# A change to a kernel

A Trainium2 kernel in Tile for eight cores. Each change is traced through the code before it is run; then its result is given, and at the end why.

## The kernel

This version passes the check below. Parts that the changes do not touch are left out, as marked.

~~~python
import concourse.bass as bass
import concourse.tile as tile
from concourse import mybir
ALL = ("core_a", "core_b", "hbm")
BF = mybir.dt.bfloat16
F32 = mybir.dt.float32
U32 = mybir.dt.uint32
AF = mybir.ActivationFunctionType
OP = mybir.AluOpType
GROUPS = [list(range(8))]
def input_shard_spec():
    return {
        "L0_attn_dt_bias": (ALL,),
        "L0_attn_A_log": (ALL,),
        "L0_attn_D": (ALL,),
        "L0_attn_norm_w": (ALL,),
        "L0_attn_out_proj_w": (None, ALL),
    }
def kernel(tc: tile.TileContext, ins: dict, outs: list) -> None:
    nc = tc.nc
    out = outs[0]
    x_in = ins["L0_attn_hidden_states"]
    W = ins["L0_attn_in_proj_w"]
    conv_w = ins["L0_attn_conv_w"]
    conv_b = ins["L0_attn_conv_b"]
    V, S, G, T, Y = nc.vector, nc.scalar, nc.gpsimd, nc.tensor, nc.sync
    EPS = 1e-5
    PE_CONV = {(0, 6), (0, 7), (0, 8), (0, 9), (1, 7), (1, 8), (1, 9)}
    ET = mybir.EngineType
    RS512 = 512.0 ** -0.5
    with (
        tc.sbuf_pool(name="const", bufs=1) as cp,
        tc.sbuf_pool(name="work", bufs=2) as wp,
# ... lines 34 to 38 left out
    ):
        pid = Y.partition_id()
        xt = [cp.tile([128, 4, 512], BF, name=f"xt{b}") for b in range(2)]
        def load_x(b, t0, n):
            S.dma_start(
                out=xt[b][:, t0 : t0 + n, :],
                in_=x_in[b, 128 * t0 : 128 * (t0 + n), :].rearrange("(t p) f -> p t f", p=128),
            )
        alog_bf = cp.tile([128, 16], BF, name="alog_bf")
        dtb_bf = cp.tile([128, 16], BF, name="dtb_bf")
        load_x(0, 0, 2)
        load_x(0, 2, 2)
        load_x(1, 0, 2)
        load_x(1, 2, 2)
        WTdt = cp.tile([128, 4, 16], BF, name="WTdt")
        WTbc = cp.tile([128, 4, 256], BF, name="WTbc")
        WTx = cp.tile([128, 4, 1024], BF, name="WTx")
        WTg = cp.tile([128, 4, 1024], BF, name="WTg")
        def load_wg(q):
            Y.dma_start_transpose(
                out=WTg[:, :, 256 * q : 256 * q + 256],
                in_=W[bass.ds(pid * 1024 + 256 * q, 256), :],
            )
        load_wg(0)
        load_wg(1)
        load_wg(2)
        load_wg(3)
        Y.dma_start(out=alog_bf[:], in_=ins["L0_attn_A_log"][:].partition_broadcast(128))
        Y.dma_start(out=dtb_bf[:], in_=ins["L0_attn_dt_bias"][:].partition_broadcast(128))
        Y.dma_start_transpose(out=WTbc[:, :, 0:128], in_=W[bass.ds(pid * 128 + 16384, 128), :])
        Y.dma_start_transpose(out=WTbc[:, :, 128:256], in_=W[bass.ds(pid * 128 + 17408, 128), :])
        Y.dma_start_transpose(out=WTdt[:], in_=W[bass.ds(pid * 16 + 18432, 16), :])
        cw_bf = cp.tile([128, 10, 4], BF, name="cw_bf")
        cb_bf = cp.tile([128, 10], BF, name="cb_bf")
        Y.dma_start(out=cw_bf[:, 8, :], in_=conv_w[bass.ds(pid * 128 + 8192, 128), 0, :])
        Y.dma_start(out=cw_bf[:, 9, :], in_=conv_w[bass.ds(pid * 128 + 9216, 128), 0, :])
        Y.dma_start(
            out=cw_bf[:, 0:8, :],
            in_=conv_w[bass.ds(pid * 1024, 1024), 0, :].rearrange("(c p) k -> p c k", p=128),
        )
        with nc.allow_non_contiguous_dma(reason="small per-channel vectors"):
            Y.dma_start(out=cb_bf[:, 8:9], in_=conv_b[bass.ds(pid * 128 + 8192, 128)].unsqueeze(1))
            Y.dma_start(out=cb_bf[:, 9:10], in_=conv_b[bass.ds(pid * 128 + 9216, 128)].unsqueeze(1))
            Y.dma_start(
                out=cb_bf[:, 0:8],
                in_=conv_b[bass.ds(pid * 1024, 1024)].rearrange("(c p) -> p c", p=128),
            )
        for q in range(4):
            Y.dma_start_transpose(
                out=WTx[:, :, 256 * q : 256 * q + 256],
                in_=W[bass.ds(pid * 1024 + (8192 + 256 * q), 256), :],
            )
        ones = cp.tile([128, 128], BF, name="ones")
        ident = cp.tile([128, 128], BF, name="ident")
        Um = cp.tile([128, 128], BF, name="Um")
        SL = cp.tile([128, 128], BF, name="SL")
        V.memset(ones[:], 1.0)
        mhalf = cp.tile([128, 4], F32, name="mhalf")
        V.memset(mhalf[:], -0.5)
        one_c = cp.tile([128, 1], F32, name="one_c")
        V.memset(one_c[:], 1.0)
        G.affine_select(out=ident[:], in_=ones[:], pattern=[[1, 128]], base=0, channel_multiplier=-1,
                        compare_op=OP.is_equal, fill=0.0)
        def rpow(dst, ms_ap, eps):
            p, n = dst.shape[0], dst.shape[1]
            tmp = wp.tile([128, 4], F32, name="rs_tmp", tag="rs_tmp")
            G.tensor_scalar(out=tmp[:p, 0:n], in0=ms_ap, scalar1=eps, scalar2=None, op0=OP.add)
            G.tensor_tensor(out=dst, in0=tmp[:p, 0:n], in1=mhalf[:p, 0:n], op=OP.pow)
        xT = [cp.tile([128, 4, 512], BF, name=f"xT{b}") for b in range(2)]
        ln_mv, ln_rs = {}, {}
        def ln_stats(b, ts):
            mv = cp.tile([128, len(ts), 2], F32, name=f"ln_mv{b}{ts[0]}")
            rs = cp.tile([128, len(ts)], F32, name=f"ln_rs{b}{ts[0]}")
            for u, t in enumerate(ts):
                st = wp.tile([128, 6], F32, name="ln_st", tag="ln_st")
                V.bn_stats(out=st[:], in_=xt[b][:, t, :])
                V.bn_aggr(out=mv[:, u, :], in_=st[:])
                ln_mv[b, t], ln_rs[b, t] = mv[:, u, :], rs[:, u : u + 1]
            rpow(rs[:], mv[:, :, 1], EPS)
        xh_t = {}
        def ln_norm(b, t):
            xh = wp.tile([128, 512], BF, name="xh", tag="xh")
            V.tensor_scalar(out=xh[:], in0=xt[b][:, t, :], scalar1=ln_mv[b, t][:, 0:1], scalar2=ln_rs[b, t],
                            op0=OP.subtract, op1=OP.mult)
            xh_t[b, t] = xh
        def ln_T(b, t, dve_evac=False):
            xh = xh_t[b, t]
            ps = psA.tile([128, 4, 128], BF, name="ps_xT", tag="A")
            for k in range(4):
                T.transpose(ps[:, k, :], xh[:, 128 * k : 128 * k + 128], ident[:])
            if dve_evac:
                V.tensor_copy(out=xT[b][:, :, 128 * t : 128 * t + 128], in_=ps[:])
            else:
                S.activation(xT[b][:, :, 128 * t : 128 * t + 128], ps[:], AF.Copy)
        cw = cp.tile([128, 10, 4], F32, name="cw")
        cb = cp.tile([128, 10], F32, name="cb")
        dtb = cp.tile([128, 16], F32, name="dtb")
        negA = cp.tile([128, 16], F32, name="negA")
        D_f = cp.tile([128, 8], F32, name="D_f")
        nw = cp.tile([128, 8], F32, name="nw")
        D_bf = cp.tile([128, 8], BF, name="D_bf")
        nw_bf = cp.tile([128, 8], BF, name="nw_bf")
        diag = {}
        for ct in range(6, 10):
            diag[ct] = cp.tile([128, 4, 128], BF, name=f"diag{ct}")
        def make_diag(ct):
            G.affine_select(out=diag[ct][:], in_=cw[:, ct, :].unsqueeze(2).to_broadcast([128, 4, 128]),
                            pattern=[[0, 4], [1, 128]], base=0, channel_multiplier=-1, compare_op=OP.is_equal, fill=0.0)
        z = w1.tile([128, 8, 16], F32, name="dt_z")
        nz = w1.tile([128, 8, 16], F32, name="dt_nz")
        dtl = w1.tile([128, 8, 16], F32, name="dt_l")
        dt = cp.tile([128, 8, 16], F32, name="dt")
        dtA = cp.tile([128, 8, 16], BF, name="dtA")
        ea = cp.tile([128, 3, 8, 16], F32, name="ea")
        wd = cp.tile([128, 8, 16], F32, name="wd")
        nUm = cp.tile([128, 128], BF, name="nUm")
        lsp = cp.tile([128, 2, 128], BF, name="lsp")
        sp = cp.tile([128, 3, 2, 128], BF, name="sp")
        rsd = w1.tile([128, 2, 128], F32, name="rsd")
        eaT = cp.tile([128, 128], BF, name="eaT")
# ... lines 159 to 161 left out
        FLOOR, BIG = -16.0, -29952.0
        dtAc = cp.tile([128, 128], BF, name="dtAc")
        Ll = cp.tile([128, 2, 8, 128], BF, name="Ll")
        Lr = cp.tile([128, 8, 4, 128], BF, name="Lr")
        hsel = cp.tile([128, 2], BF, name="hsel")
        rsel = cp.tile([128, 1], F32, name="rsel")
        def l_sel():
            idr = ident[:].rearrange("p (g r) -> p g r", r=32)
            with nc.allow_low_precision("sums of one 1 and zeros"):
                V.tensor_reduce(out=hsel[:], in_=idr[:, :, 4:10].rearrange("p g (c a) -> p c g a", c=2), op=OP.add,
                                axis=mybir.AxisListType.XY)
                V.tensor_reduce(out=rsel[:], in_=idr[:, :, 0:3], op=OP.add, axis=mybir.AxisListType.XY)
        def l_init():
            for g in range(4):
                r = slice(32 * g, 32 * g + 32)
                G.affine_select(out=Ll[r, 0, 0, :], in_=ones[r, :], pattern=[[1, 128]], base=54,
                                channel_multiplier=-6, compare_op=OP.is_ge, fill=0.0)
                G.affine_select(out=Ll[r, 0, 0, :], in_=Ll[r, 0, 0, :], pattern=[[-1, 128]], base=-49,
                                channel_multiplier=6, compare_op=OP.is_ge, fill=0.0)
                G.affine_select(out=Lr[r, 0, 0:2, :], in_=hsel[r, :].unsqueeze(2).to_broadcast([32, 2, 128]),
                                pattern=[[0, 2], [1, 128]], base=54, channel_multiplier=-6, compare_op=OP.is_ge,
                                fill=BIG)
        def l_rep1():
            V.tensor_scalar(out=Ll[:, 1, 0, :], in0=Ll[:, 0, 0, :], scalar1=rsel[:], scalar2=None, op0=OP.add)
            V.tensor_copy(out=Ll[:, 0, :, :], in_=Ll[:, 1, 0:1, :].to_broadcast([128, 8, 128]))
            V.tensor_copy(out=Ll[:, 1, 1:8, :], in_=Ll[:, 0, 1:8, :])
        def l_rep2():
            V.tensor_copy(out=Lr[:, 0, 2:4, :], in_=Lr[:, 0, 0:2, :])
            V.tensor_copy(out=Lr[:, 1:8, :, :], in_=Lr[:, 0:1, :, :].to_broadcast([128, 7, 4, 128]))
        def l_splits():
            V.tensor_copy(out=sp[:, 0, :, :], in_=psq_t[0][:, 0:2, :])
            V.tensor_tensor(out=rsd[:], in0=psq_t[0][:, 0:2, :], in1=sp[:, 0, :, :], op=OP.subtract)
            G.tensor_copy(out=sp[:, 1, :, :], in_=rsd[:])
            G.tensor_tensor(out=sp[:, 2, :, :], in0=rsd[:], in1=sp[:, 1, :, :], op=OP.subtract)
        def l_out():
            Y.dma_start(out=d_e.rearrange("t (h i) -> (t h) i", i=128), in_=eaT[:])
            Y.dma_start(out=d_c.rearrange("k p i -> p k i"), in_=sp[:, :, 0, :])
            for k in range(3):
                Y.dma_start(out=d_q[:, k, :, :].rearrange("h t j -> t h j"), in_=sp[:, k, 1, :])
        def l_in():
            for g in range(4):
                Y.dma_start(
                    out=Lr[32 * g : 32 * g + 3, 1:8, :, :].rearrange("k t h i -> k t (h i)"),
                    in_=d_c.rearrange("k (t g h) i -> g k t (h i)", g=4, h=4)[g, :, 1:8, :],
                )
                for u in range(2):
                    Y.dma_start(out=Ll[32 * g + 4 : 32 * g + 10, u, :, :].rearrange("r t j -> r (t j)"),
                                in_=d_q[4 * g + 2 * u : 4 * g + 2 * u + 2, :, :, :].rearrange("h k t j -> (h k) (t j)"))
        psq_t = {}
        def dt_mm():
            ps = psA.tile([128, 8, 16], F32, name="ps_dt", tag="A")
            for b in range(2):
                for t in range(4):
                    for k in range(4):
                        T.matmul(ps[:, 4 * b + t, :], lhsT=xT[b][:, k, 128 * t : 128 * t + 128], rhs=WTdt[:, k, :],
                                 start=(k == 0), stop=(k == 3))
            V.tensor_tensor(out=z[:], in0=ps[:], in1=dtb[:].unsqueeze(1).to_broadcast([128, 8, 16]), op=OP.add)
            V.scalar_tensor_tensor(out=nz[:], in0=z[:], scalar=-1.0, in1=z[:], op0=OP.mult, op1=OP.min)
        def dt_softplus():
            S.activation(nz[:], nz[:], AF.Exp)
            S.activation(dtl[:], nz[:], AF.Ln, bias=one_c[:])
        def dt_decay():
            V.scalar_tensor_tensor(out=dt[:], in0=z[:], scalar=0.0, in1=dtl[:], op0=OP.max, op1=OP.add)
            V.tensor_tensor(out=dtA[:], in0=dt[:], in1=negA[:].unsqueeze(1).to_broadcast([128, 8, 16]), op=OP.mult)
            V.tensor_scalar(out=nz[:], in0=dt[:], scalar1=1e-30, scalar2=None, op0=OP.max)
            S.activation(dtl[:], nz[:], AF.Ln)
            dl = dtl[:].rearrange("p a b -> p (a b)")
            G.tensor_copy(out=lsp[:, 0, :], in_=dl)
            G.tensor_tensor(out=lsp[:, 1, :], in0=dl, in1=lsp[:, 0, :], op=OP.subtract)
            V.tensor_scalar(out=dtAc[:], in0=dtA[:].rearrange("p a b -> p (a b)"), scalar1=FLOOR, scalar2=None,
                            op0=OP.max)
        def dt_cs():
            ps2 = psA.tile([128, 3, 128], F32, name="ps_cs", tag="A")
            for i, m in enumerate((Um, ones, SL)):
                T.matmul(ps2[:, i, :], lhsT=m[:], rhs=dtA[:].rearrange("p a b -> p (a b)"), start=True, stop=True)
            S.activation(ea[:].rearrange("p a b c -> p a (b c)"), ps2[:], AF.Exp)
            V.tensor_tensor(out=wd[:], in0=ea[:, 2, :, :], in1=dt[:], op=OP.mult)
            psq = psA.tile([128, 3, 128], F32, name="ps_q", tag="A")
            T.matmul(psq[:, 2, :], lhsT=dtA[:].rearrange("p a b -> p (a b)"), rhs=Um[:], start=True, stop=True)
            T.matmul(psq[:, 0, :], lhsT=dtAc[:], rhs=Um[:], start=True, stop=True)
            T.matmul(psq[:, 1, :], lhsT=dtAc[:], rhs=nUm[:], start=True, stop=False)
            T.matmul(psq[:, 1, :], lhsT=lsp[:, 0, :], rhs=ident[:], start=False, stop=False)
            T.matmul(psq[:, 1, :], lhsT=lsp[:, 1, :], rhs=ident[:], start=False, stop=True)
            S.activation(eaT[:], psq[:, 2, :], AF.Exp)
            psq_t[0] = psq
        xcm = [cp.tile([128, 10, 512], BF, name=f"xcm{b}") for b in range(2)]
        xtok = [cp.tile([128, 4, 1024], BF, name=f"xtok{b}") for b in range(2)]
        btok = [cp.tile([128, 4, 128], BF, name=f"btok{b}") for b in range(2)]
        NX = 4
        xraw = [cp.tile([128, 4 + 512], BF, name=f"xraw{i}") for i in range(NX)]
# ... lines 252 to 255 left out
        def flush(n=0):
            while len(pend) > n:
                pend.pop(0)()
        def x_done(b, ct):
            if ct < 8:
                Y.dma_start_transpose(out=xtok[b][:, :, 128 * ct : 128 * ct + 128], in_=xcm[b][:, ct, :])
            elif ct == 8:
                Y.dma_start_transpose(out=btok[b][:], in_=xcm[b][:, 8, :])
        last_taps = []
        def last_tap():
            if last_taps:
                last_taps.pop()()
        def proj_ct(b, ct, dve_first=False, dve_evac=False):
            ps = psA.tile([128, 512], F32, name="ps_x", tag="A")
            for k in range(4):
                w = WTx[:, k, 128 * ct : 128 * ct + 128] if ct < 8 else WTbc[:, k, 128 * (ct - 8) : 128 * (ct - 7)]
                T.matmul(ps[:], lhsT=w, rhs=xT[b][:, k, :], start=(k == 0), stop=(k == 3))
            if (b, ct) in PE_CONV:
                xr = xraw[cnt[0] % NX]
                cnt[0] += 1
                if dve_evac:
                    V.tensor_copy(out=xr[:, 4:], in_=ps[:])
                else:
                    S.activation(xr[:, 4:], ps[:], AF.Copy)
                def second():
                    ps2 = psA.tile([128, 512], F32, name="ps_c", tag="A")
                    for k in range(4):
                        T.matmul(ps2[:], lhsT=diag[ct][:, k, :], rhs=xr[:, 1 + k : 513 + k], start=(k == 0),
                                 stop=(k == 3))
                    S.activation(xcm[b][:, ct, :], ps2[:], AF.Silu, bias=cb[:, ct : ct + 1])
                    x_done(b, ct)
            else:
                acc = w4.tile([128, 512], F32, name="cacc", tag="cacc")
                if dve_first:
                    V.tensor_scalar(out=acc[:], in0=ps[:], scalar1=cw[:, ct, 3:4], scalar2=cb[:, ct : ct + 1],
                                    op0=OP.mult, op1=OP.add)
                else:
                    S.activation(acc[:], ps[:], AF.Identity, bias=cb[:, ct : ct + 1], scale=cw[:, ct, 3:4])
                def tap(k):
                    s = 3 - k
                    V.scalar_tensor_tensor(out=acc[:, s:], in0=ps[:, : 512 - s], scalar=cw[:, ct, k : k + 1],
                                           in1=acc[:, s:], op0=OP.mult, op1=OP.add)
                tap(2)
                last_tap()
                tap(1)
                last_taps.append(lambda: tap(0))
                mine = last_taps[0]
                def second():
                    if last_taps and last_taps[0] is mine:
                        last_tap()
                    S.activation(xcm[b][:, ct, :], acc[:], AF.Silu)
                    x_done(b, ct)
            pend.append(second)
        gt = [cp.tile([128, 4, 1024], BF, name=f"gt{b}") for b in range(2)]
        def proj_gate(b, t, h):
            ps = psA.tile([128, 512], F32, name="ps_g", tag="A")
            for k in range(4):
                T.matmul(ps[:], lhsT=xT[b][:, k, 128 * t : 128 * t + 128], rhs=WTg[:, k, 512 * h : 512 * h + 512],
                         start=(k == 0), stop=(k == 3))
            S.activation(gt[b][:, t, 512 * h : 512 * h + 512], ps[:], AF.Silu)
        diagD = cp.tile([128, 8, 128], BF, name="diagD")
        WoT = cp.tile([128, 8, 512], BF, name="WoT")
# ... lines 318 to 320 left out
        def make_R(i):
            b, t = bt(i)
            Rt[i] = wp.tile([128, 16, 128], BF, name="R", tag="M")
            G.affine_select(out=Rt[i][:], in_=dtA[:, i, :].unsqueeze(2).to_broadcast([128, 16, 128]),
                            pattern=[[0, 16], [1, 128]], base=0, channel_multiplier=-1, compare_op=OP.is_ge, fill=0.0)
        def xv(i):
            b, t = bt(i)
            return xtok[b][:, t, :].rearrange("p (h d) -> p h d", d=64)
        def make_xd(i, eng):
            xdt[i] = w3.tile([128, 16, 64], BF, name="xd", tag="xd")
            eng.tensor_tensor(out=xdt[i][:], in0=xv(i), in1=wd[:, i, :].unsqueeze(2).to_broadcast([128, 16, 64]),
                              op=OP.mult)
        def make_xs(i, eng):
            eng.tensor_tensor(out=xv(i), in0=xv(i), in1=dt[:, i, :].unsqueeze(2).to_broadcast([128, 16, 64]),
                              op=OP.mult)
        def make_dec(i):
            b, t = bt(i)
            if t in (1, 2):
                dect[i] = w1.tile([128, 1024], BF, name="dec", tag="dec")
                for h in range(2):
                    hs = slice(512 * h, 512 * h + 512)
                    G.tensor_tensor(out=dect[i][:, hs].rearrange("p (h d) -> p h d", d=64),
                                    in0=state[i - 1][:, hs].rearrange("p (h d) -> p h d", d=64),
                                    in1=ea[:, 1, i, 8 * h : 8 * h + 8].unsqueeze(2).to_broadcast([128, 8, 64]),
                                    op=OP.mult)
        def do_GT(i):
            b, t = bt(i)
            tok = slice(128 * t, 128 * t + 128)
            ps = psA.tile([128, 128], F32, name="ps_G", tag="A")
            T.matmul(ps[:], lhsT=xcm[b][:, 8, tok], rhs=xcm[b][:, 9, tok], start=True, stop=True)
            GTmt[i] = wp.tile([128, 128], BF, name="GTm", tag="GTm")
            V.tensor_tensor(out=GTmt[i][:], in0=ps[:], in1=Um[:], op=OP.mult)
            Mt[i] = wp.tile([128, 16, 128], BF, name="M", tag="M")
        def do_L0(i, q):
            ps = psA.tile([128, 4, 128], F32, name="ps_L", tag="A")
            T.matmul(ps[:], lhsT=SL[:], rhs=Rt[i][:, 4 * q : 4 * q + 4, :], start=True, stop=True)
            Lt[i, q] = ps
        def do_L(i):
            for g in range(4):
                Lt[i, g] = psA.tile([128, 4, 128], F32, name="ps_L", tag="A")
            for u in range(2):
                for g in range(4):
                    r = slice(32 * g, 32 * g + 32)
                    T.matmul(Lt[i, g][:, 2 * u : 2 * u + 2, :], lhsT=Ll[r, u, i, :], rhs=Lr[r, i, 2 * u : 2 * u + 2, :],
                             start=True, stop=True, tile_position=(32 * g, 0))
        Ls = {}
        def do_E(i, q):
            if i < 2:
                if q == 0:
                    both = wp.tile([128, 16, 128], BF, name="L0", tag="CE")
                    Ls[i, 0], Ls[i, 1] = both[:, 0:8, :], both[:, 8:16, :]
            elif q % 2 == 0:
                Ls[i, q // 2] = wp.tile([128, 8, 128], BF, name="L", tag="L")[:]
            d = 4 * (q % 2)
            S.activation(Ls[i, q // 2][:, d : d + 4, :], Lt[i, q][:], AF.Exp)
        def do_M(i, j):
            src = Ls[i, j]
            V.tensor_tensor(out=Mt[i][:, 8 * j : 8 * j + 8, :], in0=src,
                            in1=GTmt[i][:].unsqueeze(1).to_broadcast([128, 8, 128]), op=OP.mult)
        eaB, CEt = {}, {}
        def load_eaB(i):
            k = len(eaB) % 2
            eaB[i] = WTg[:, :, 512 * k : 512 * k + 512]
            Y.dma_start(out=eaB[i], in_=d_e[i, :].rearrange("(q c) -> q c", q=4).partition_broadcast(128))
        def do_CE(i, lo, hi, eng):
# ... lines 386 to 388 left out
            if i not in CEt:
                CEt[i] = wp.tile([128, 16, 128], BF, name="CE", tag="CE")
# ... lines 391 to 396 left out
        def do_s(i, h):
            b, t = bt(i)
            if t == 3:
                return
            ps = psA.tile([128, 512], F32, name="ps_s", tag="A")
            T.matmul(ps[:], lhsT=btok[b][:, t, :], rhs=xdt[i][:, 8 * h : 8 * h + 8, :], start=True, stop=True)
            pss_t[i, h] = ps
        def do_Sn(i, h):
# ... lines 405 to 407 left out
            if h == 0:
                state[i] = wp.tile([128, 1024], BF, name="Sn", tag="Sn")
# ... lines 410 to 415 left out
        def do_y(i, h):
            b, t = bt(i)
            tok = slice(128 * t, 128 * t + 128)
            ps = psA.tile([128, 512], F32, name="ps_y", tag="A")
# ... lines 420 to 433 left out
        def do_v(i, h):
            b, t = bt(i)
            if h == 0:
                vt[i] = wp.tile([128, 1024], BF, name="v", tag="v")
            V.tensor_tensor(out=vt[i][:, 512 * h : 512 * h + 512], in0=psy_t[i, h][:],
                            in1=gt[b][:, t, 512 * h : 512 * h + 512], op=OP.mult)
        pst_t = {}
        def do_T(i):
            if i < 4:
                vTt[i] = wp.tile([128, 8, 128], BF, name="vT", tag="vT")
                Y.dma_start_transpose(out=vTt[i][:], in_=vt[i][:])
                return
            ps = psA.tile([128, 8, 128], BF, name="ps_t", tag="A")
            for c in range(8):
                T.transpose(ps[:, c, :], vt[i][:, 128 * c : 128 * c + 128], ident[:])
            pst_t[i] = ps
            vTt[i] = wp.tile([128, 8, 128], BF, name="vT", tag="vT")
        def do_evac(i):
            if i < 4:
                return
            S.activation(vTt[i][:], pst_t[i][:], AF.Copy)
        def do_T_half(i, h):
            if h == 0:
                vTt[i] = wp.tile([128, 8, 128], BF, name="vT", tag="vT")
            ps = psA.tile([128, 4, 128], BF, name="ps_t", tag="A")
            for c in range(4):
                T.transpose(ps[:, c, :], vt[i][:, 512 * h + 128 * c : 512 * h + 128 * c + 128], ident[:])
            if h == 0:
                S.activation(vTt[i][:, 0:4, :], ps[:], AF.Copy)
            else:
                V.tensor_copy(out=vTt[i][:, 4:8, :], in_=ps[:])
        ss_t = {}
        def do_sq(i):
            ss_t[i] = wp.tile([128, 1], F32, name="ss", tag="ss")
            sq = w1.tile([128, 1024], BF, name="sq", tag="sq")
            S.activation(sq[:], vt[i][:], AF.Square, scale=1.0 / 32.0, accum_out=ss_t[i][:])
        def do_rr(i):
            rrt[i] = wp.tile([128, 1], F32, name="rr", tag="rr")
            rpow(rrt[i][:], ss_t[i][:], EPS)
        def do_out(i, half):
            if half == 0:
                zt[i] = psA.tile([128, 512], F32, name="ps_z", tag="A")
            for c in range(4 * half, 4 * half + 4):
                T.matmul(zt[i][:], lhsT=vTt[i][:, c, :], rhs=WoT[:, c, :], start=(c == 0), stop=(c == 7))
        def do_part(i):
            b, t = bt(i)
            S.activation(part[b][:, t, :], zt[i][:], AF.Copy, scale=rrt[i][:])
        baseT = cp.tile([128, 4, 512], BF, name="baseT")
        GAT = cp.tile([128, 4, 256], BF, name="GAT")
        gw = cp.tile([28, 512], BF, name="gw")
        lb = cp.tile([128, 4, 224], BF, name="lb")
        lbT = cp.tile([112, 2, 512], BF, name="lbT")
        xown = cp.tile([128, 512], BF, name="xown")
        xoc = cp.tile([128, 512], BF, name="xoc")
        iota_u = cp.tile([128, 28], mybir.dt.int32, name="iota_u")
        iota_f = cp.tile([128, 28], F32, name="iota_f")
        def ffn_loads():
            Y.dma_start_transpose(out=GAT[:, :, 0:224], in_=ins["L0_ffn_lora_A"][:, :, :].rearrange("e r d -> (e r) d"))
            Y.dma_start(out=gw[:], in_=ins["L0_ffn_gate_W"][:, :])
            lbv = ins["L0_ffn_lora_B"][:, :, :].rearrange("e (c p) r -> p c e r", p=128)
            for c in range(4):
                Y.dma_start(out=lb[:, c, :].rearrange("p (e r) -> p e r", r=8), in_=lbv[:, c, :, :])
            for i in range(8):
                b, t = bt(i)
                Y.dma_start(out=xown[16 * i : 16 * i + 16, :], in_=x_in[b, bass.ds(pid * 16 + 128 * t, 16), :])
        wsum = cp.tile([128, 16], F32, name="wsum")
        bsum = cp.tile([128, 4], F32, name="bsum")
        def scale_wo(ct):
            if ct % 2:
                V.tensor_scalar(out=WoT[:, ct, :], in0=WoT[:, ct, :], scalar1=nw[:, ct : ct + 1], scalar2=None,
                                op0=OP.mult, op1=OP.add, accum_out=wsum[:, ct : ct + 1])
                return
            S.activation(WoT[:, ct, :], WoT[:, ct, :], AF.Copy, scale=nw[:, ct : ct + 1],
                         accum_out=wsum[:, ct : ct + 1])
        def center_wo(cts):
            if 0 in cts:
                V.tensor_scalar(out=wsum[:, 8:16], in0=wsum[:, 0:8], scalar1=1.0 / 512.0, scalar2=None, op0=OP.mult)
            for ct in cts:
                V.tensor_scalar(out=WoT[:, ct, :], in0=WoT[:, ct, :], scalar1=wsum[:, 8 + ct : 9 + ct],
                                scalar2=None, op0=OP.subtract)
        lbs = {}
        def ffn_prep_g():
            ps = psA.tile([128, 4, 32], BF, name="ps_gw", tag="A")
            for k in range(4):
                T.transpose(ps[:, k, 0:28], gw[:, 128 * k : 128 * k + 128], ident[:28, :28])
            S.activation(GAT[:, :, 224:252], ps[:, :, 0:28], AF.Copy)
        def ffn_prep_t():
            for j in range(2):
                ps = psA.tile([128, 4, 128], BF, name="ps_lb", tag="A")
                for c in range(4):
                    T.transpose(ps[:112, c, :], lb[:, c, 112 * j : 112 * j + 112], ident[:])
                sm = wp.tile([112, 1], F32, name="lbs", tag="lbs")
                S.activation(lbT[:, j, :], ps[:112].rearrange("p c o -> p (c o)"), AF.Copy, accum_out=sm[:])
                lbs[j] = sm
        def ffn_prep_c():
            for j in range(2):
                sm = lbs[j]
                V.tensor_scalar(out=sm[:], in0=sm[:], scalar1=1.0 / 512.0, scalar2=None, op0=OP.mult)
                V.tensor_scalar(out=lbT[:, j, :], in0=lbT[:, j, :], scalar1=sm[:], scalar2=None, op0=OP.subtract)
        btree = {}
        def ffn_prep_b():
            n, src = 256, baseT
            tree = wp.tile([128, 4, 256], F32, name="tree", tag="M")
            while n >= 16:
                G.tensor_tensor(out=tree[:, :, 0:n], in0=src[:, :, 0:n], in1=src[:, :, n : 2 * n], op=OP.add)
                n, src = n // 2, tree
            btree[0] = tree
        def ffn_prep_b2():
            V.tensor_reduce(out=bsum[:], in_=btree[0][:, :, 0:16], op=OP.add, axis=mybir.AxisListType.X)
            V.tensor_scalar(out=bsum[:], in0=bsum[:], scalar1=1.0 / 512.0, scalar2=None, op0=OP.mult)
            G.tensor_tensor(out=baseT[:], in0=baseT[:], in1=bsum[:].unsqueeze(2).to_broadcast([128, 4, 512]),
                            op=OP.subtract)
        def xown_prep():
            st = wp.tile([128, 6], F32, name="xo_st", tag="xo_st")
            mv = wp.tile([128, 2], F32, name="xo_mv", tag="xo_mv")
            V.bn_stats(out=st[:], in_=xown[:])
            V.bn_aggr(out=mv[:], in_=st[:])
            V.tensor_scalar(out=xoc[:], in0=xown[:], scalar1=mv[:, 0:1], scalar2=None, op0=OP.subtract)
        sel = cp.tile([128, 208], BF, name="sel")
# ... lines 553 to 557 left out
        def open_sends():
            S.activation(rx0[:, 0, 0:1], vTt[3][:, 0, 0:1], AF.Copy)
            cm = tc.collective(replica_groups=GROUPS, shared_outs=dsts, sems=5)
            opened.append((cm, cm.__enter__()))
        def send(j):
            cc = opened[0][1]
            src = part[0][:] if j == 0 else part[1][:, j - 1, :]
            pat = "R (S q) t f -> S (R q) t f" if j == 0 else "R (S q) f -> S (R q) f"
            incs[j] = cc.remote_dma_broadcast_einops(dsts[j], src, remote_sem=cc.sems[j], rearrange=pat)
        def recv(j):
            cm, cc = opened[0]
            cc.wait_inc(cc.sems[j], incs[j], acquire=[dsts[j]])
            if j == 4:
                cm.__exit__(None, None, None)
        def do_red(i):
            g, m, first, last = (0, 96, 0, 5) if i < 6 else (1, 128, 6, 7)
            if i == first:
                red[g] = psA.tile([m, 512], F32, name="ps_red", tag="A")
            T.matmul(red[g][:], lhsT=sel[:, 112 - 16 * i : 112 - 16 * i + m], rhs=rx[i], start=(i == first),
                     stop=(i == last))
        fin = cp.tile([128, 512], BF, name="fin")
# ... lines 579 to 582 left out
        def open_gather():
            cm = tc.collective(replica_groups=GROUPS, shared_outs=gdst, sems=3)
            gopen.append((cm, cm.__enter__()))
        def gather(k):
            cc = gopen[0][1]
            b, t0, m = gath[k]
            r = 64 * b + 16 * t0
            gincs[k] = cc.remote_dma_broadcast_einops(gdst[k], fin[r : r + 16 * m, :], remote_sem=cc.sems[k],
                                                      repeat="R (t q) f -> S (R q) t f", sizes={"q": 16})
        def gathered(k):
            cm, cc = gopen[0]
            cc.wait_inc(cc.sems[k], gincs[k], acquire=[gdst[k]])
            if k == 2:
                cm.__exit__(None, None, None)
        def store(k):
            b, t0, m = gath[k]
            Y.dma_start(out=out[b, 128 * t0 : 128 * (t0 + m), :].rearrange("(t p) f -> p t f", p=128), in_=gdst[k])
        tw = {k: cp.tile([128, 1], F32, name=f"t_{k}") for k in
              ("ms1", "rs1", "ms2", "rs2", "e3", "b3", "ms3", "s3", "df", "ex", "p0")}
        x2T = cp.tile([128, 4, 128], BF, name="x2T")
        m8, i8, if8 = cp.tile([128, 8], F32, name="m8"), cp.tile([128, 8], U32, name="i8"), cp.tile([128, 8], F32,
                                                                                                   name="if8")
        q01 = cp.tile([128, 2, 28], F32, name="q01")
        hg = cp.tile([128, 224], BF, name="hg")
        hT = cp.tile([112, 2, 128], BF, name="hT")
        x1c = w1.tile([128, 512], BF, name="x1c", tag="x1c")
        x1f = w1.tile([128, 512], F32, name="x1f", tag="x1f")
        b1 = cp.tile([128, 1], F32, name="b1")
        phalf = cp.tile([128, 1], F32, name="phalf")
        class Tail:
            def __init__(self, g, lo, hi):
                self.g, self.n, self.R = g, hi, slice(lo, hi)
                self.w = {k: t[lo:hi, :] for k, t in tw.items()}
            def sqacc(self, src, dst, bias):
                j = w1.tile([128, 1024], BF, name="sq", tag="sq")
                S.activation(j[self.R, 0:512], src, AF.Square, scale=RS512, bias=bias[self.R, :], accum_out=dst)
            def s1(self):
                w, R = self.w, self.R
                self.sqacc(red[self.g][R, :], w["ms1"], b1)
                G.tensor_tensor(out=w["rs1"], in0=w["ms1"], in1=mhalf[R, 0:1], op=OP.pow)
            def s2a(self):
                R = self.R
                V.scalar_tensor_tensor(out=x1c[R, :], in0=red[self.g][R, :], scalar=self.w["rs1"], in1=xoc[R, :],
                                       op0=OP.mult, op1=OP.add)
            def s2q(self):
                self.sqacc(x1c[self.R, :], self.w["ms2"], b1)
            def s2(self):
                n, R = self.n, self.R
                ps = psA.tile([128, 4, n], BF, name="ps_x2", tag="A")
                for k in range(4):
                    T.transpose(ps[:, k, :], x1c[:n, 128 * k : 128 * k + 128], ident[:n, :n])
                V.tensor_copy(out=x2T[:, :, R], in_=ps[:, :, R])
            def s2r(self):
                w, R = self.w, self.R
                G.tensor_tensor(out=w["rs2"], in0=w["ms2"], in1=mhalf[R, 0:1], op=OP.pow)
            def s2b(self):
                w, R = self.w, self.R
                G.tensor_scalar(out=w["e3"], in0=w["ms2"], scalar1=EPS / 512.0, scalar2=None, op0=OP.mult)
                G.tensor_tensor(out=w["b3"], in0=w["e3"], in1=phalf[R, :], op=OP.pow)
            def s3(self):
                n = self.n
                self.psg = psA.tile([n, 32], F32, name="ps_lg", tag="A")
                self.psr = psA.tile([n, 256], F32, name="ps_r", tag="A")
                for ps, lo, hi in ((self.psg, 224, 252), (self.psr, 0, 224)):
                    for k in range(4):
                        T.matmul(ps[:, 0 : hi - lo], lhsT=x2T[:, k, :n], rhs=GAT[:, k, lo:hi], start=(k == 0),
                                 stop=(k == 3))
            def s3b(self, ks=range(4)):
                if 0 in ks:
                    self.psb = psA.tile([self.n, 512], F32, name="ps_b", tag="A")
                for k in ks:
                    T.matmul(self.psb[:], lhsT=x2T[:, k, : self.n], rhs=baseT[:, k, :], start=(k == 0), stop=False)
# ... lines 655 to 675 left out
            def s5(self):
                n, R = self.n, self.R
                psh = psA.tile([112, 2, n], BF, name="ps_h", tag="A")
                for j in range(2):
                    T.transpose(psh[:, j, :], hg[:n, 112 * j : 112 * j + 112], ident[:n, :n])
                V.tensor_copy(out=hT[:, :, R], in_=psh[:, :, R])
            def s6a(self):
                R = self.R
                V.scalar_tensor_tensor(out=x1f[R, :], in0=red[self.g][R, :], scalar=self.w["rs1"], in1=xown[R, :],
                                       op0=OP.mult, op1=OP.add)
            def s6(self):
                for j in range(2):
                    T.matmul(self.psb[:], lhsT=hT[:, j, : self.n], rhs=lbT[:, j, :], start=False, stop=(j == 1))
            def s6q(self):
                w, R = self.w, self.R
                self.sqacc(self.psb[R, :], w["ms3"], tw["b3"])
            def s6r(self):
                w, R = self.w, self.R
                G.tensor_tensor(out=w["s3"], in0=w["ms3"], in1=mhalf[R, 0:1], op=OP.pow)
            def s7(self):
                R = self.R
                V.scalar_tensor_tensor(out=fin[R, :], in0=self.psb[R, :], scalar=self.w["s3"], in1=x1f[R, :],
                                       op0=OP.mult, op1=OP.add)
        eA = cp.tile([128, 16], F32, name="eA")
        warm = cp.tile([128, 512], BF, name="warm")
        V.memset(warm[:], 0.0)
        def keep_warm(n):
            ps = psA.tile([128, 512], F32, name="ps_w", tag="A")
            for _ in range(n):
                T.matmul(ps[:], lhsT=warm[:, 0:128], rhs=warm[:], start=True, stop=True)
        keep_warm(11)
        S.activation(eA[:, 0:1], one_c[:], AF.Silu)
        ln_stats(0, (0,))
        ln_stats(0, (1,))
        ln_norm(0, 0)
        ln_T(0, 0)
        ln_stats(0, (2, 3))
        ln_norm(0, 1)
        ln_T(0, 1)
        proj_gate(0, 0, 0)
        ln_stats(1, (0,))
        ln_norm(0, 2)
        ln_norm(0, 3)
        ln_T(0, 2)
        ln_T(0, 3)
        G.affine_select(out=Um[:], in_=ones[:], pattern=[[1, 128]], base=0, channel_multiplier=-1,
                        compare_op=OP.is_ge, fill=0.0)
        G.affine_select(out=SL[:], in_=ones[:], pattern=[[-1, 128]], base=0, channel_multiplier=1,
                        compare_op=OP.is_gt, fill=0.0)
        V.tensor_scalar(out=nUm[:], in0=Um[:], scalar1=-1.0, scalar2=None, op0=OP.mult)
        G.iota(iota_u[:], pattern=[[1, 28]], base=0, channel_multiplier=0)
        proj_gate(0, 0, 1)
        ln_stats(1, (1,))
        proj_gate(0, 1, 0)
        ln_norm(1, 0)
        ln_stats(1, (2,))
        ln_norm(1, 1)
        ln_stats(1, (3,))
        ln_T(1, 0)
        proj_gate(0, 1, 1)
        l_sel()
        l_init()
        ln_T(1, 1)
        for t in (2, 3):
            ln_norm(1, t)
            ln_T(1, t)
        V.tensor_copy(out=iota_f[:], in_=iota_u[:])
        V.memset(sel[:], 0.0)
        V.memset(b1[:], (EPS / 512.0) ** 0.5)
        V.memset(phalf[:], 0.5)
        with nc.allow_low_precision("sums of one 1 and seven 0"):
            V.tensor_reduce(out=sel[:, 112:128], in_=ident[:].rearrange("p (r q) -> p q r", q=16), op=OP.add,
                            axis=mybir.AxisListType.X)
        V.tensor_copy(out=dtb[:], in_=dtb_bf[:])
        V.tensor_copy(out=cw[:], in_=cw_bf[:])
        make_diag(8)
        make_diag(9)
        with nc.allow_non_contiguous_dma(reason="small per-channel vectors"):
            dv = ins["L0_attn_D"][:].rearrange("(c two) -> two c", two=2)
            G.dma_start(out=D_bf[0:64, :], in_=dv[0, :].partition_broadcast(64))
            G.dma_start(out=D_bf[64:128, :], in_=dv[1, :].partition_broadcast(64))
            G.dma_start(out=nw_bf[:], in_=ins["L0_attn_norm_w"][:].rearrange("(c p) -> p c", p=128))
        dt_mm()
        V.tensor_copy(out=cb[:], in_=cb_bf[:])
        S.activation(eA[:], alog_bf[:], AF.Exp)
        dt_softplus()
        V.tensor_scalar(out=negA[:], in0=eA[:], scalar1=-1.0, scalar2=None, op0=OP.mult)
        proj_ct(0, 8, dve_evac=True)
        proj_ct(0, 9, dve_evac=True)
        dt_decay()
        make_R(0)
        make_R(1)
        proj_ct(0, 0, dve_first=True)
        dt_cs()
        l_rep1()
        l_rep2()
        l_splits()
        proj_ct(0, 1, dve_first=True)
        proj_ct(0, 2, dve_first=True)
        for q in range(4):
            do_L0(0, q)
            do_E(0, q)
        for q in range(4):
            do_L0(1, q)
            do_E(1, q)
        flush(2)
        G.tensor_copy(out=nw[:], in_=nw_bf[:])
        G.tensor_copy(out=D_f[:], in_=D_bf[:])
        make_diag(7)
        make_diag(6)
        gates = [(b, t, h) for h in range(2) for b in range(2) for t in range(4) if b or t > 1]
        seq = ("g X03 P07 X04 g P06 X05 g P18 X10 P19 X11 g P17 X12 g X13 X14 g X15 g X16 g g g g g").split()
        for item in seq:
            if item == "g":
                proj_gate(*gates.pop(0))
                if len(gates) == 5:
                    load_eaB(1)
                continue
            b, ct = int(item[1]), int(item[2])
            proj_ct(b, ct, dve_evac=False)
            flush(3)
            if item == "X03":
                Y.dma_start_transpose(out=baseT[:], in_=ins["L0_ffn_base_W"][:, :])
                Y.dma_start_transpose(out=WoT[:], in_=ins["L0_attn_out_proj_w"][:, :])
            if item == "X05":
                do_GT(0)
                do_M(0, 0)
# ... lines 803 to 812 left out
            if item == "X15":
                center_wo(range(8))
            if item == "X03":
                for c in range(8):
                    G.affine_select(out=diagD[:, c, :], in_=D_f[:, c : c + 1].to_broadcast([128, 128]),
                                    pattern=[[1, 128]], base=0, channel_multiplier=-1, compare_op=OP.is_equal,
                                    fill=0.0)
            if item == "X11":
                l_out()
                l_in()
                ffn_loads()
            if item == "X04":
                ffn_prep_b()
            if item == "P17":
# ... lines 827 to 833 left out
        POOL = {2: [4], 3: [5, 6]}
        OUT = {0: [], 1: [], 2: [0], 3: [1], 4: [2, 3], 5: [4], 6: [5]}
        NEXT = {1: 3, 2: 5, 3: 6, 5: 7}
# ... lines 837 to 969 left out
~~~

## The check

Each version is built for the chip and then run in the instruction-level simulator with its race detector on. The run must end, and the outputs must be finite and agree with the reference within bounds. A version can fail by a data race, a semaphore race, a deadlock, NaN or inf, wrong values, a read of memory that it has not written, or a refusal by the build. The simulator fills memory that was never written with NaN and refuses most reads of bytes that still belong to an earlier tile. Tile gives a tile its slot at its first write; tiles of one tag take their slots in the order in which the code first writes them, while other ready work may be reordered; a deadlock over slots is found when the kernel is built.

## Change 1, to the kernel above

~~~diff
--- before.py
+++ after.py
@@ -39,8 +39,8 @@
     ):
         pid = Y.partition_id()
         xt = [cp.tile([128, 4, 512], BF, name=f"xt{b}") for b in range(2)]
-        def load_x(b, t0, n):
-            S.dma_start(
+        def load_x(b, t0, n, eng=S):
+            eng.dma_start(
                 out=xt[b][:, t0 : t0 + n, :],
                 in_=x_in[b, 128 * t0 : 128 * (t0 + n), :].rearrange("(t p) f -> p t f", p=128),
             )
@@ -49,7 +49,6 @@
         load_x(0, 0, 2)
         load_x(0, 2, 2)
         load_x(1, 0, 2)
-        load_x(1, 2, 2)
         WTdt = cp.tile([128, 4, 16], BF, name="WTdt")
         WTbc = cp.tile([128, 4, 256], BF, name="WTbc")
         WTx = cp.tile([128, 4, 1024], BF, name="WTx")
@@ -61,33 +60,46 @@
             )
         load_wg(0)
         load_wg(1)
+        load_x(1, 2, 2, Y)
         load_wg(2)
         load_wg(3)
+        Y.dma_start_transpose(out=WTdt[:], in_=W[bass.ds(pid * 16 + 18432, 16), :])
         Y.dma_start(out=alog_bf[:], in_=ins["L0_attn_A_log"][:].partition_broadcast(128))
         Y.dma_start(out=dtb_bf[:], in_=ins["L0_attn_dt_bias"][:].partition_broadcast(128))
         Y.dma_start_transpose(out=WTbc[:, :, 0:128], in_=W[bass.ds(pid * 128 + 16384, 128), :])
         Y.dma_start_transpose(out=WTbc[:, :, 128:256], in_=W[bass.ds(pid * 128 + 17408, 128), :])
-        Y.dma_start_transpose(out=WTdt[:], in_=W[bass.ds(pid * 16 + 18432, 16), :])
+        def load_wx(q):
+            Y.dma_start_transpose(
+                out=WTx[:, :, 256 * q : 256 * q + 256],
+                in_=W[bass.ds(pid * 1024 + (8192 + 256 * q), 256), :],
+            )
+        load_wx(0)
         cw_bf = cp.tile([128, 10, 4], BF, name="cw_bf")
         cb_bf = cp.tile([128, 10], BF, name="cb_bf")
-        Y.dma_start(out=cw_bf[:, 8, :], in_=conv_w[bass.ds(pid * 128 + 8192, 128), 0, :])
-        Y.dma_start(out=cw_bf[:, 9, :], in_=conv_w[bass.ds(pid * 128 + 9216, 128), 0, :])
         Y.dma_start(
             out=cw_bf[:, 0:8, :],
             in_=conv_w[bass.ds(pid * 1024, 1024), 0, :].rearrange("(c p) k -> p c k", p=128),
         )
         with nc.allow_non_contiguous_dma(reason="small per-channel vectors"):
-            Y.dma_start(out=cb_bf[:, 8:9], in_=conv_b[bass.ds(pid * 128 + 8192, 128)].unsqueeze(1))
-            Y.dma_start(out=cb_bf[:, 9:10], in_=conv_b[bass.ds(pid * 128 + 9216, 128)].unsqueeze(1))
             Y.dma_start(
                 out=cb_bf[:, 0:8],
                 in_=conv_b[bass.ds(pid * 1024, 1024)].rearrange("(c p) -> p c", p=128),
             )
-        for q in range(4):
-            Y.dma_start_transpose(
-                out=WTx[:, :, 256 * q : 256 * q + 256],
-                in_=W[bass.ds(pid * 1024 + (8192 + 256 * q), 256), :],
-            )
+        load_wx(1)
+        Y.dma_start(out=cw_bf[:, 8, :], in_=conv_w[bass.ds(pid * 128 + 8192, 128), 0, :])
+        Y.dma_start(out=cw_bf[:, 9, :], in_=conv_w[bass.ds(pid * 128 + 9216, 128), 0, :])
+        with nc.allow_non_contiguous_dma(reason="small per-channel vectors"):
+            Y.dma_start(out=cb_bf[:, 8:9], in_=conv_b[bass.ds(pid * 128 + 8192, 128)].unsqueeze(1))
+            Y.dma_start(out=cb_bf[:, 9:10], in_=conv_b[bass.ds(pid * 128 + 9216, 128)].unsqueeze(1))
+        load_wx(2)
+        load_wx(3)
+        D_bf = cp.tile([128, 8], BF, name="D_bf")
+        nw_bf = cp.tile([128, 8], BF, name="nw_bf")
+        with nc.allow_non_contiguous_dma(reason="small per-channel vectors"):
+            dv = ins["L0_attn_D"][:].rearrange("(c two) -> two c", two=2)
+            Y.dma_start(out=D_bf[0:64, :], in_=dv[0, :].partition_broadcast(64))
+            Y.dma_start(out=D_bf[64:128, :], in_=dv[1, :].partition_broadcast(64))
+            Y.dma_start(out=nw_bf[:], in_=ins["L0_attn_norm_w"][:].rearrange("(c p) -> p c", p=128))
         ones = cp.tile([128, 128], BF, name="ones")
         ident = cp.tile([128, 128], BF, name="ident")
         Um = cp.tile([128, 128], BF, name="Um")
@@ -136,8 +148,6 @@
         negA = cp.tile([128, 16], F32, name="negA")
         D_f = cp.tile([128, 8], F32, name="D_f")
         nw = cp.tile([128, 8], F32, name="nw")
-        D_bf = cp.tile([128, 8], BF, name="D_bf")
-        nw_bf = cp.tile([128, 8], BF, name="nw_bf")
         diag = {}
         for ct in range(6, 10):
             diag[ct] = cp.tile([128, 4, 128], BF, name=f"diag{ct}")
@@ -182,12 +192,12 @@
                                 pattern=[[0, 2], [1, 128]], base=54, channel_multiplier=-6, compare_op=OP.is_ge,
                                 fill=BIG)
         def l_rep1():
-            V.tensor_scalar(out=Ll[:, 1, 0, :], in0=Ll[:, 0, 0, :], scalar1=rsel[:], scalar2=None, op0=OP.add)
-            V.tensor_copy(out=Ll[:, 0, :, :], in_=Ll[:, 1, 0:1, :].to_broadcast([128, 8, 128]))
-            V.tensor_copy(out=Ll[:, 1, 1:8, :], in_=Ll[:, 0, 1:8, :])
+            G.tensor_scalar(out=Ll[:, 1, 0, :], in0=Ll[:, 0, 0, :], scalar1=rsel[:], scalar2=None, op0=OP.add)
+            G.tensor_copy(out=Ll[:, 0, :, :], in_=Ll[:, 1, 0:1, :].to_broadcast([128, 8, 128]))
+            G.tensor_copy(out=Ll[:, 1, 1:8, :], in_=Ll[:, 0, 1:8, :])
         def l_rep2():
-            V.tensor_copy(out=Lr[:, 0, 2:4, :], in_=Lr[:, 0, 0:2, :])
-            V.tensor_copy(out=Lr[:, 1:8, :, :], in_=Lr[:, 0:1, :, :].to_broadcast([128, 7, 4, 128]))
+            G.tensor_copy(out=Lr[:, 0, 2:4, :], in_=Lr[:, 0, 0:2, :])
+            G.tensor_copy(out=Lr[:, 1:8, :, :], in_=Lr[:, 0:1, :, :].to_broadcast([128, 7, 4, 128]))
         def l_splits():
             V.tensor_copy(out=sp[:, 0, :, :], in_=psq_t[0][:, 0:2, :])
             V.tensor_tensor(out=rsd[:], in0=psq_t[0][:, 0:2, :], in1=sp[:, 0, :, :], op=OP.subtract)
@@ -240,10 +250,12 @@
             T.matmul(psq[:, 2, :], lhsT=dtA[:].rearrange("p a b -> p (a b)"), rhs=Um[:], start=True, stop=True)
             T.matmul(psq[:, 0, :], lhsT=dtAc[:], rhs=Um[:], start=True, stop=True)
             T.matmul(psq[:, 1, :], lhsT=dtAc[:], rhs=nUm[:], start=True, stop=False)
+            S.activation(eaT[:], psq[:, 2, :], AF.Exp)
+            psq_t[0] = psq
+        def dt_lnd():
+            psq = psq_t[0]
             T.matmul(psq[:, 1, :], lhsT=lsp[:, 0, :], rhs=ident[:], start=False, stop=False)
             T.matmul(psq[:, 1, :], lhsT=lsp[:, 1, :], rhs=ident[:], start=False, stop=True)
-            S.activation(eaT[:], psq[:, 2, :], AF.Exp)
-            psq_t[0] = psq
         xcm = [cp.tile([128, 10, 512], BF, name=f"xcm{b}") for b in range(2)]
         xtok = [cp.tile([128, 4, 1024], BF, name=f"xtok{b}") for b in range(2)]
         btok = [cp.tile([128, 4, 128], BF, name=f"btok{b}") for b in range(2)]
@@ -709,36 +721,64 @@
         ln_stats(0, (1,))
         ln_norm(0, 0)
         ln_T(0, 0)
-        ln_stats(0, (2, 3))
+        ln_stats(0, (2,))
         ln_norm(0, 1)
         ln_T(0, 1)
+        ln_stats(0, (3,))
         proj_gate(0, 0, 0)
+        ln_norm(0, 2)
+        ln_T(0, 2)
         ln_stats(1, (0,))
-        ln_norm(0, 2)
         ln_norm(0, 3)
-        ln_T(0, 2)
+        proj_gate(0, 1, 0)
         ln_T(0, 3)
+        ln_stats(1, (1,))
+        ln_norm(1, 0)
         G.affine_select(out=Um[:], in_=ones[:], pattern=[[1, 128]], base=0, channel_multiplier=-1,
                         compare_op=OP.is_ge, fill=0.0)
+        proj_gate(0, 2, 0)
+        ln_T(1, 0)
+        ln_stats(1, (2,))
+        ln_norm(1, 1)
+        proj_gate(0, 3, 0)
+        ln_T(1, 1)
+        ln_stats(1, (3,))
+        ln_norm(1, 2)
+        proj_gate(1, 0, 0)
+        ln_T(1, 2)
+        ln_norm(1, 3)
+        ln_T(1, 3)
         G.affine_select(out=SL[:], in_=ones[:], pattern=[[-1, 128]], base=0, channel_multiplier=1,
                         compare_op=OP.is_gt, fill=0.0)
+        G.iota(iota_u[:], pattern=[[1, 28]], base=0, channel_multiplier=0)
+        V.tensor_copy(out=dtb[:], in_=dtb_bf[:])
+        dt_mm()
+        S.activation(eA[:], alog_bf[:], AF.Exp)
+        dt_softplus()
         V.tensor_scalar(out=nUm[:], in0=Um[:], scalar1=-1.0, scalar2=None, op0=OP.mult)
-        G.iota(iota_u[:], pattern=[[1, 28]], base=0, channel_multiplier=0)
-        proj_gate(0, 0, 1)
-        ln_stats(1, (1,))
-        proj_gate(0, 1, 0)
-        ln_norm(1, 0)
-        ln_stats(1, (2,))
-        ln_norm(1, 1)
-        ln_stats(1, (3,))
-        ln_T(1, 0)
-        proj_gate(0, 1, 1)
+        V.tensor_scalar(out=negA[:], in0=eA[:], scalar1=-1.0, scalar2=None, op0=OP.mult)
+        proj_ct(0, 8, dve_evac=True)
+        proj_ct(0, 9, dve_evac=True)
+        V.tensor_copy(out=cw[:], in_=cw_bf[:])
+        V.tensor_copy(out=cb[:], in_=cb_bf[:])
+        dt_decay()
+        make_R(0)
+        make_R(1)
+        proj_ct(0, 0, dve_first=True)
+        proj_ct(0, 1, dve_first=True)
+        dt_cs()
+        proj_ct(0, 2, dve_first=True)
+        dt_lnd()
+        l_splits()
+        for q in range(4):
+            do_L0(0, q)
+            do_E(0, q)
+        make_diag(8)
+        make_diag(9)
+        for q in range(4):
+            do_L0(1, q)
+            do_E(1, q)
         l_sel()
-        l_init()
-        ln_T(1, 1)
-        for t in (2, 3):
-            ln_norm(1, t)
-            ln_T(1, t)
         V.tensor_copy(out=iota_f[:], in_=iota_u[:])
         V.memset(sel[:], 0.0)
         V.memset(b1[:], (EPS / 512.0) ** 0.5)
@@ -746,45 +786,13 @@
         with nc.allow_low_precision("sums of one 1 and seven 0"):
             V.tensor_reduce(out=sel[:, 112:128], in_=ident[:].rearrange("p (r q) -> p q r", q=16), op=OP.add,
                             axis=mybir.AxisListType.X)
-        V.tensor_copy(out=dtb[:], in_=dtb_bf[:])
-        V.tensor_copy(out=cw[:], in_=cw_bf[:])
-        make_diag(8)
-        make_diag(9)
-        with nc.allow_non_contiguous_dma(reason="small per-channel vectors"):
-            dv = ins["L0_attn_D"][:].rearrange("(c two) -> two c", two=2)
-            G.dma_start(out=D_bf[0:64, :], in_=dv[0, :].partition_broadcast(64))
-            G.dma_start(out=D_bf[64:128, :], in_=dv[1, :].partition_broadcast(64))
-            G.dma_start(out=nw_bf[:], in_=ins["L0_attn_norm_w"][:].rearrange("(c p) -> p c", p=128))
-        dt_mm()
-        V.tensor_copy(out=cb[:], in_=cb_bf[:])
-        S.activation(eA[:], alog_bf[:], AF.Exp)
-        dt_softplus()
-        V.tensor_scalar(out=negA[:], in0=eA[:], scalar1=-1.0, scalar2=None, op0=OP.mult)
-        proj_ct(0, 8, dve_evac=True)
-        proj_ct(0, 9, dve_evac=True)
-        dt_decay()
-        make_R(0)
-        make_R(1)
-        proj_ct(0, 0, dve_first=True)
-        dt_cs()
-        l_rep1()
-        l_rep2()
-        l_splits()
-        proj_ct(0, 1, dve_first=True)
-        proj_ct(0, 2, dve_first=True)
-        for q in range(4):
-            do_L0(0, q)
-            do_E(0, q)
-        for q in range(4):
-            do_L0(1, q)
-            do_E(1, q)
         flush(2)
         G.tensor_copy(out=nw[:], in_=nw_bf[:])
         G.tensor_copy(out=D_f[:], in_=D_bf[:])
         make_diag(7)
         make_diag(6)
-        gates = [(b, t, h) for h in range(2) for b in range(2) for t in range(4) if b or t > 1]
-        seq = ("g X03 P07 X04 g P06 X05 g P18 X10 P19 X11 g P17 X12 g X13 X14 g X15 g X16 g g g g g").split()
+        gates = [(b, t, h) for h in range(2) for b in range(2) for t in range(4) if h or (b and t)]
+        seq = ("g X03 P07 X04 g P06 X05 g P18 X10 P19 X11 g P17 X12 g X13 X14 g X15 g X16 g g g g").split()
         for item in seq:
             if item == "g":
                 proj_gate(*gates.pop(0))
@@ -823,6 +831,9 @@
                 ffn_loads()
             if item == "X04":
                 ffn_prep_b()
+                l_init()
+                l_rep1()
+                l_rep2()
             if item == "P17":
                 for i in range(3):
                     make_xd(i, G)
~~~

### Trace

1. The hunks in order.
   - `load_x` gains `eng=S`. The load of `xt[1][:, 2:4]` moves to Y, between `load_wg(1)` and `load_wg(2)`.
   - The Y loads of `WTdt`, `WTx`, `cw_bf` and `cb_bf` are reordered. The loads of `D_bf` and `nw_bf` move from G to Y, with their tiles declared earlier.
   - `l_rep1` and `l_rep2` move from V to G (`Ll`, `Lr`).
   - The last two matmuls into `psq[:, 1, :]` move into `dt_lnd`, and the `eaT` activation now precedes them.
   - The prologue is reordered: layer norm, gates, `dt_mm`, `proj_ct`, `dt_cs`, `make_diag`, `do_L0`/`do_E`, `l_sel`. `ln_stats(0, (2, 3))` is split in two.
   - The `gates` filter changes, and `seq` ends with one "g" fewer.
   - `l_init`, `l_rep1` and `l_rep2` now run at item X04.

2. Loads. The default `eng=S` is evaluated at the `def`, after `V, S, G, T, Y` are bound.
   - `load_wx(q)` for q=0, 1, 3 fills `WTx` columns 0:256, 256:512 and 768:1024 from W rows offset 8192, 8448 and 8960, and q=2 fills the middle. The four cover 1024 columns, as the removed loop did.
   - `cw_bf` still gets 0:8, 8 and 9, and `cb_bf` gets 0:8, 8:9 and 9:10. Every byte is written before the copies to `cw` and `cb`.
   - All load transposes stay on Y, so no second transposing stream appears among these lines. The corruption that the Trainium skill describes on the DMA page, between streams issued from two queues, is not set up here.

3. Could the move of D and norm_w from G to Y be refused? The same page allows a casting DMA on GpSimd only. The tiles are BF. The neighbouring small vectors A_log, dt_bias and conv_b already load into BF tiles on Y, and W goes through two-byte transposes on Y, so the kernel's inputs reach it as BF. D and norm_w go into `_bf` tiles and are widened afterwards by `G.tensor_copy(out=D_f[:], in_=D_bf[:])`, which a cast in the DMA would have made needless. Their input dtype is not printed, so a small doubt stays. Shapes are unchanged: `dv` gives 2 rows of 8, each broadcast to 64 partitions, and `allow_non_contiguous_dma` encloses them.

4. Layer-norm order. Does each read follow its producer?
   - `ln_norm(0, 2)` follows `ln_stats(0, (2,))`, `ln_norm(0, 3)` follows `ln_stats(0, (3,))`, and `ln_norm(1, 3)` follows `ln_stats(1, (3,))`.
   - The names `ln_mv02` and `ln_mv03` are distinct, and the extra bytes are a few per partition.
   - The `xh` tag has two slots. At most one normalised tile awaits its transpose in the new order.
   - `proj_gate(0, 3, 0)` follows `ln_T(0, 3)`, and `proj_gate(1, 0, 0)` follows `ln_T(1, 0)`. `dt_mm` reads all eight token blocks and follows `ln_T(1, 3)`.
   - `dtb` is copied just before `dt_mm`.

5. Constants. `Um` and `SL` are written before `dt_cs` and `do_L0`. `nUm` precedes `dt_cs`. `negA` precedes `dt_decay`. `cw` and `cb` come after `proj_ct(0, 8)` and `(0, 9)`, but both are in `PE_CONV`: their first halves only evacuate `ps` to `xraw`. `proj_ct(0, 0)` is the first reader, after both copies. `diag[8]` and `diag[9]` are read in `second`, which `flush(2)` runs; `make_diag(8)` and `make_diag(9)` are above it.

6. Does splitting `psq` lose the partial sum? The order in the bank is [:, 2] start, [:, 0] start, [:, 1] start with `nUm`, then the `eaT` read of [:, 2], then `proj_ct(0, 2)`, then two matmuls with `start=False`. The Trainium skill on PSUM says that `first_mm` clears bits over the whole bank; the last start there is that of [:, 1] itself, so its bits remain set and both later matmuls add. `proj_ct(0, 2)` writes another live tile, which cannot share the bank, since `psq` stays allocated until `l_splits` reads it.

7. The `eaT` read now sits while the group in [:, 1] is open. Is that a conflict? The read touches [:, 2], a finished group, and that page says a synchronised read in the middle of a group is allowed. ScalarE and TensorE share the bank here, so a collision would need them unordered; Tile's bank tracking orders two engines' accesses within one tensor, and both go through the one tile `ps_q`. `l_splits` on V follows `dt_lnd` and reads the completed sum.

8. Slots of tag A. `ps_x` of (0, 2) stays live until its tap(0), which `last_tap` runs inside X03. Between them come eight `ps_L`, two `ps_c` and one `ps_g`, then X03's own `ps_x`. That sequence after (0, 2) is what the old order had also; only `ps_q` is held across one more `ps_x`, and its releasing readers wait on `lsp` and `sp`, none of which needs a new bank. No cycle forms. With five entries, `flush(2)` pops 8, 9 and 0; `second` of (0, 0) finds `last_taps[0]` is that of (0, 2), not its own, and its own tap ran in `proj_ct(0, 1)`.

9. Gates. The old filter gave 12 entries for 12 "g". The new one gives (1,1,0), (1,2,0), (1,3,0) and eight with h=1: 11. The new `seq` holds seven "g" up to X15's follower and four at the end: 11, so no pop from an empty list. The five moved up are (0,0..3,0) and (1,0,0); no gate is lost or doubled.

10. `load_eaB(1)` fires at 5 left, after six pops, at the "g" following X14. If it is the first load, k=0 and it overwrites `WTg[:, :, 0:512]`. The readers of that half are the h=0 gates: five in the prologue and the first three pops, all written earlier, so the write waits on them. `d_e` is written by `l_out` at X11, which precedes X14.

11. `l_init` at X04. `hsel` and `rsel` come from `l_sel`, before the loop. `l_init` fills `Ll[:, 0, 0]` and `Lr[:, 0, 0:2]` on all four 32-row groups, then `l_rep1` and `l_rep2` fill the rest. `l_in` overwrites selected rows at X11; X04 comes earlier in `seq`, although its `if` is printed later. So the exact rows are not erased. The moved copies read and write SBUF only, legal on G, with `rsel` a [128, 1] scalar. Each lane reads its own partition, and Tile puts the waits. `ffn_prep_b` ahead of them on G takes a tag M slot after R(0) and R(1), then M(0) at X05: an unchanged order.

12. The forecast is a pass. The riskiest new access is the resumed accumulation in `dt_lnd`, closed by the absence of any later `start=True` in the `psq` bank. The remaining doubt lies in the unprinted dtype of D and norm_w and in lines left out around the later items.

Verdict before the run: it passes the check (chance of passing: 82 in 100).

### Result

The version passed the check.

## Why change 1 passed

A near version produced NaN or inf:

~~~text
concourse.bass_interp.WorkerFailure: Worker process crashed during simulation: 1 (exit code 1), 2 (exit code 1), 3 (exit code 1), 4 (exit code 1), 5 (exit code 1), 6 (exit code 1), 7 (exit code 1), 8 (exit code 1)
Worker 1 raised bass_rust.NonfiniteError: d_e_192 has 262144 nan elements, 100%
(The other workers' errors are in this exception's `raised`, and on stderr.)
~~~

From that version to this one:

~~~diff
--- before.py
+++ after.py
@@ -797,5 +797,5 @@
             if item == "g":
                 proj_gate(*gates.pop(0))
-                if len(gates) == 8:
+                if len(gates) == 5:
                     load_eaB(1)
                 continue
~~~

The version holds because `load_eaB(1)` reads `d_e` only after `l_out` has written it. That scratch row has no writer before item X11, and the read's place is set by a count.

The new filter leaves 3 entries with h=0 and 8 with h=1, 11 in all. The seq has "g" after X04, X05, X11, X12 and X14, besides the first. Six pops leave 5, so `if len(gates) == 5:` fires at the "g" after X14, past X11.

The near version's `== 8` fires after three pops, at the "g" after X05. There `eaB[i]` is loaded from `d_e[i, :]` before any write to it in the code. The message says `d_e_192` has 262144 nan elements, 100%: one row of 16 x 128 = 2048 values, broadcast to 128 partitions, is 262144. Memory never written is NaN.

The rule comes from the code and the message: Tile orders a read after writes already traced, and cannot wait for one that comes later. With the old gates, 8 would have fired after four pops, at the "g" after X11, so the change's own filter and seq make 8 too early for `d_e` (not run).

The trace in hindsight. The forecast was right. Step 10 decided it: six pops, the "g" after X14, and `l_out` at X11; the counts recheck, as do step 9's 11 entries. Step 9 is false in "The five moved up": gates (0,0,0) and (0,1,0) were already in the old prologue, so three moved up, (0,2,0), (0,3,0) and (1,0,0), while (0,0,1) and (0,1,1) moved down into the list.

Step 11 is false in "Each lane reads its own partition" as a reason for safety on Pool. `l_init` on the slice from 32 to 63 runs on cores 0 and 1, counted from the operand's start; `l_rep1` from start 0 gives those partitions to cores 2 and 3. A wait or an explicit drain between them is needed on the chip.

Step 8's "No cycle forms" was reached without the psA size, whose lines are left out. The pass settles that build question and step 3's dtype doubt.

To carry over. When a change alters a work list or its schedule and a load is triggered by how many entries remain, recount the pops and check that the trigger still falls after the write of the scratch it reads.
